# A change to a kernel

A Trainium2 kernel in raw Bass. Each change is traced through the code before it is run; then its result is given, and at the end why.

## The inputs

From the reference program:

~~~python
kernel_name = 'mk_adaln_ffn_d2_seqx_r2_8f540e'
~~~

The reference program's inputs, by name, type and shape:

~~~text
x: float32 [4, 1024, 1024]
fside_BxSxS_0: float32 [4, 1024, 1024]
cond_512: float32 [4, 256]
L0_cond_w: float32 [1024]
L0_cond_u: float32 [1024]
L0_ffn_weight: float32 [1024, 1024]
L0_ffn_scale_weight: float32 [1024]
L0_ffn_bias: float32 [1024]
L1_cond_w: float32 [1024]
L1_cond_u: float32 [1024]
L1_ffn_norm_w: float32 [1024]
L1_ffn_router_w: float32 [32, 1024]
L1_ffn_w1: float32 [32, 1024, 1024]
L1_ffn_w2: float32 [32, 512, 1024]
L1_ffn_sg: float32 [1024, 1024]
L1_ffn_su: float32 [1024, 1024]
L1_ffn_sd: float32 [1024, 1024]
~~~

## The kernel

This version passes the check below. Parts that the changes do not touch are left out, as marked.

~~~python
import concourse.bass as bass
from concourse import mybir
from contextlib import ExitStack
import numpy as np
BATCH, SEQ, CH, COND = 4, 1024, 1024, 256
EXPERTS, TOPK, INNER = 32, 4, 512
SHARED = 1024
P = 128
CB = CH // P
TOK = BATCH * SEQ
TT = TOK // P
BLOCKS = BATCH * CB
# ... lines 13 to 17 left out
UNITS_PER_HALF = BLOCKS // HALVES
# ... lines 19 to 23 left out
PUTS = 4
# ... lines 25 to 41 left out
def adaln_moe(nc, x_t, side_t, cond, w_all, u_all, lin_sb, norm_w, router_t, shared_w, expert_w, out):
# ... lines 43 to 46 left out
    ratio_dram = nc.dram_tensor("ratio_dram", (BLOCKS * P, SEQ), f32).ap()
    gated_dram = nc.dram_tensor("gated_dram", (BLOCKS * P, SEQ), f32).ap()
# ... lines 49 to 52 left out
    with ctx:
# ... lines 54 to 77 left out
        work = sb("work", part0 + 11 * HALF)
        K, X, EK, EKV, W, F, G, N = (work[:, i * SEQ:(i + 1) * SEQ] for i in range(8))
        side_of, x_of = (K, X), (X, K)
# ... lines 81 to 91 left out
        RESET, LG, CAND, INCL, SPARE = K, X, EK, F, G
        HOT = [b.bitcast(bf16)[:, i * SEQ:(i + 1) * SEQ] for b in (EKV, W) for i in range(2)]
# ... lines 94 to 105 left out
        decay = sb("decay", 2 * BLOCKS)
        uu = sb("uu", 2 * BLOCKS)
        open_part, past, edge, cap, low = (sb(name, 2 * BLOCKS) for name in ("open_part", "past", "edge", "cap", "low"))
# ... lines 109 to 115 left out
        before = sb("before", P, bf16)
# ... lines 117 to 119 left out
        neg_gain = sb("neg_gain", BLOCKS)
# ... lines 121 to 132 left out
        for name in (
            "k_in x_in ramp consts_in cond_in kc ek ekv euk h_fwd h_edge h_bwd h_all den g_ln g_inv nf n_edge nb "
# ... lines 135 to 138 left out
            "fill_set fill_out add_idx_set apart entry_ready listed_in slots_in cols_set w_hi w_lo w1_read w2_read "
# ... lines 140 to 154 left out
        def apart(eng):
            eng.sem_inc(s["apart"], 1)
        def wait(eng, name, value):
            if not (isinstance(value, int) and value <= 0):
                eng.wait_ge(s[name], value)
# ... lines 160 to 167 left out
        def final(h, which=HALVES - 1):
# ... lines 169 to 202 left out
        def with_halves(eng, unit, fill, tail, alone, weights=lambda: None):
            with eng.Fori(0, UNITS_PER_HALF - 1) as v:
                for par in range(2):
                    unit(2 * v + par, par, lambda i: alone(2 * v + par, i))
# ... lines 207 to 225 left out
        def _(sp):
# ... lines 227 to 236 left out
            def load_piece(h, k, step):
                for j in range(2):
                    wait(sp, "chunk" if j == 0 else "product", h * STEPS + (k - SLOTS + 1))
# ... lines 240 to 248 left out
            def load_cl(h, c):
                rows, cols = half_rows(h, c)
                if c < 2:
                    wait(sp, "c1", (h - 1) * CB + (CB - 2 + c + 1))
                else:
                    wait(sp, "c_lo", h * CB + (c - 1))
# ... lines 255 to 265 left out
            def load_xl(h, o):
                rows, cols = half_rows(h, o)
                wait(sp, "res", h * CB + (o - 1))
# ... lines 269 to 298 left out
            def unit(u, par, fill):
# ... lines 300 to 321 left out
                if isinstance(u, int) and u == 2 * UNITS_PER_HALF - 1:
                    return
                if i == 4:
                    load_raw(u + 1, 0)
                    load_raw(u + 1, 1)
                if i == 7:
                    load_raw(u + 1, 2)
                    load_raw(u + 1, 3)
            def weights():
                for m in range(4):
                    sp.wait_ge(split_sem[m], 8 * 16 + 1)
                for k, i in first_half[:AHEAD]:
                    load_piece(0, k, i)
            sp.wait_ge(s["prep"], 1)
            sp.dma_start(K, side_t[0:P, :]).then_inc(s["k_in"], 16)
            sp.wait_ge(s["gated"], 1)
            sp.dma_start(X, x_t[0:P, :]).then_inc(s["x_in"], 16)
            for m in range(4):
                load_raw(0, m)
            with_halves(sp, unit, fill, tail, alone, weights)
            def load_weights(j):
                for q in range(GROUPS):
                    sp.wait_ge(s["w_lo"], (j - 1) * PIECES + (2 * q + 3 if q < 4 else q + 6))
                    sp.dma_start(stage[:, q * GC:(q + 1) * GC],
                                 expert_w[ds((j * GROUPS + q) * P, P), :]).then_inc(w_in[q], 16)
            load_weights(1)
            with sp.Fori(2, EXPERTS) as j:
                load_weights(j)
        @block.gpsimd
        def _(pool):
            pool.memset(ident[:, :], 0.0).then_inc(s["masks"], 1)
            pool.memset(allb[:, :], 1.0).then_inc(s["masks"], 1)
            pool.memset(before[:, :], 1.0).then_inc(s["masks"], 1)
            pool.memset(ones[:, :], 1.0).then_inc(s["masks"], 1)
            pool.wait_ge(s["masks"], 4)
            pool.affine_select(out=ident[:, :], in_=ident[:, :], compare_op=ALU.not_equal, fill=1.0,
                               base=0, pattern=[[-1, P]], channel_multiplier=1).then_inc(s["masks"], 1)
            pool.affine_select(out=before[:, :], in_=before[:, :], compare_op=ALU.is_gt, fill=0.0,
                               base=0, pattern=[[1, P]], channel_multiplier=-1).then_inc(s["masks"], 1)
            pool.memset(neg_ident, 0.0).then_inc(s["masks"], 1)
            pool.wait_ge(s["masks"], 7)
            pool.affine_select(out=neg_ident, in_=neg_ident, compare_op=ALU.not_equal, fill=-1.0,
                               base=0, pattern=[[-1, P]], channel_multiplier=1).then_inc(s["masks"], 1)
            pool.iota(ramp[:, :], pattern=[[1, EXPERTS]], base=0, channel_multiplier=0).then_inc(s["ramp"], 1)
            pool.memset(no_slots, 0).then_inc(s["fill_set"], 1)
            pool.wait_ge(s["fill_set"], 1)
            pool.iota(no_slots.rearrange("p (c w) -> p c w", w=2)[:, :, 0], pattern=[[0, COLUMNS]],
                      base=TOK, channel_multiplier=1).then_inc(s["fill_set"], 1)
            pool.wait_ge(s["fill_set"], 2)
            pool.dma_start(slots_dram.rearrange("(p c) w -> p (c w)", p=P), no_slots).then_inc(s["fill_out"], 16)
            def gather_rows(g):
                at = pool.value_load(cols[0:1, ds(g, 1)], min_val=0, max_val=COLUMNS - 1)
                pool.tensor_copy(listed[:, ds(g * 2, 2)], slots[:, ds(at * 2, 2)]).then_inc(s["listed_in"], 1)
                pool.tensor_copy(row_idx[:, :], slots[:, ds(at * 2, 1)]).then_inc(s["row_idx_set"], 1)
                pool.wait_ge(s["listed_in"], g + 1)
                pool.wait_ge(s["row_idx_set"], g + 1)
                apart(pool)
                pool.indirect_dma_start(hx, None, rows_dram[:, :],
                                        bass.IndirectOffsetOnAxis(row_idx[:, :].bitcast(u32), 0)).then_inc(s["rows_in"], 16)
            def add_rows(g):
                pool.wait_ge(s["y_hi"], g + 2)
                pool.wait_ge(s["y_lo"], g + 2)
                pool.wait_ge(s["y_out"], 16 * (g + 1))
                pool.tensor_copy(add_idx[:, :], listed[:, ds(g * 2, 1)]).then_inc(s["add_idx_set"], 1)
                pool.wait_ge(s["add_idx_set"], g + 1)
                apart(pool)
                pool.indirect_dma_start(out[:, :], bass.IndirectOffsetOnAxis(add_idx[:, :].bitcast(u32), 0),
                                        y, None, compute_op=ALU.add).then_inc(s["y_out"], 16)
            def put_entries(t):
                par = t % PUTS
                if t >= PUTS:
                    pool.wait_ge(put_sem[par], t // PUTS * (16 * TOPK))
                for k in range(TOPK):
                    apart(pool)
                    pool.indirect_dma_start(slots_dram[:, :],
                                            bass.IndirectOffsetOnAxis(where[:, t * TOPK + k:t * TOPK + k + 1].bitcast(u32), 0),
                                            entry[:, 2 * (t * TOPK + k):2 * (t * TOPK + k) + 2], None).then_inc(put_sem[par], 16)
            def clip(u, par):
                pool.wait_ge(s["k_in"], (u + 1) * 16)
                wait(pool, "h_fwd", u * 2)
# ... lines 402 to 411 stand in the diff
            pool.iota(entry.rearrange("p (t k w) -> p t k w", k=TOPK, w=2)[:, :, :, 0],
                      pattern=[[P, TT], [0, TOPK]], base=0, channel_multiplier=1).then_inc(s["ramp"], 1)
            pool.iota(listed[:, 0:LIST_TILES], pattern=[[1, LIST_TILES]], base=0, channel_multiplier=0).then_inc(s["ramp"], 1)
            pool.wait_ge(s["ramp"], 3)
            pool.wait_ge(s["fill_out"], 16)
            pool.wait_ge(s["entry_ready"], 1)
            for t in range(EARLY):
                put_entries(t)
            pool.wait_ge(s["entry_ready"], 2)
            for t in range(EARLY, TT):
                put_entries(t)
            for q in range(PUTS):
                pool.wait_ge(put_sem[q], 16 * (TT // PUTS * TOPK))
            pool.wait_ge(s["res"], HALVES * CB)
            pool.dma_start(slots, slots_dram.rearrange("(p c) w -> p (c w)", p=P)).then_inc(s["slots_in"], 16)
            pool.wait_ge(s["zero_out"], 16)
            pool.wait_ge(s["z_out"], 16 * HALVES)
            pool.wait_ge(s["cols_set"], 1)
            pool.wait_ge(s["slots_in"], 16)
            gather_rows(0)
            pool.wait_ge(s["x_tr"], 1)
            gather_rows(1)
            tiles = pool.value_load(cuts[0:1, EXPERTS - 1:EXPERTS], min_val=EXPERTS - 1, max_val=ROUTED_TILES - 2) + 2
            pool.wait_ge(s["x_tr"], 2)
            gather_rows(2)
            pool.wait_ge(s["o_out"], 16 * HALVES * CB + 1)
            with pool.Fori(1, tiles) as g:
                pool.wait_ge(s["x_tr"], g + 2)
                gather_rows(g + 2)
                add_rows(g - 1)
            add_rows(tiles - 1)
            pool.wait_ge(s["rows_in"], (tiles + 2) * 16)
            pool.wait_ge(s["y_out"], (tiles + 1) * 16)
        @block.scalar
        def _(sc):
            sc.wait_ge(s["prep"], 1)
            sc.activation(tf[:, :], tf[:, :], ACT.Sigmoid).then_inc(s["prep_act"], 1)
            sc.wait_ge(s["cond_in"], 32)
            sc.activation(ww[:, :], ww[:, :], ACT.Exp).then_inc(s["prep_act"], 1)
            sc.wait_ge(s["prep_act"], 2)
            sc.activation(ww[:, :], ww[:, :], ACT.Exp, scale=-1.0).then_inc(s["prep_act"], 1)
            def sigmoid(place, src, steps, n, out_sem, bias=0.0):
                sc.activation(place, src, ACT.Exp, scale=-1.0, bias=bias).then_inc(s[steps], 1)
                sc.wait_ge(s[steps], n * 2 + 1)
                sc.activation(place, place, ACT.Ln, bias=ones[:, 0:1]).then_inc(s[steps], 1)
                sc.wait_ge(s[steps], n * 2 + 2)
                sc.activation(place, place, ACT.Exp, scale=-1.0).then_inc(s[out_sem], 1)
            def side_exp(u):
                sc.wait_ge(s["kc"], u + 1)
                sc.activation(EK, EK, ACT.Exp).then_inc(s["ek"], 1)
            def load_side(u, par):
                sc.wait_ge(s["gated"], u + 1)
                sc.dma_start(side_of[par], side_t[ds(u % BLOCKS * P, P), :]).then_inc(s["k_in"], 16)
            def load_x(u, par):
                sc.wait_ge(s["wv_done"], 2 * u)
                sc.dma_start(x_of[par], x_t[ds(u % BLOCKS * P, P), :]).then_inc(s["x_in"], 16)
            def unit(u, par, fill):
                fill(0)
                def edges(l):
                    at = ds(u + l * BLOCKS, 1)
                    sc.wait_ge(s["h_fwd"], u * 2 + l + 1)
                    apart(sc)
                    sc.activation(edge_in[:, 0:1], F[:, SEQ - 1:SEQ], ACT.Copy, scale=edge[:, at]).then_inc(s["h_edge"], 1)
                    sc.wait_ge(s["nf"], u * 2 + l + 1)
                    apart(sc)
                    sc.activation(edge_in[:, 1:2], G[:, SEQ - 1:SEQ], ACT.Copy, scale=edge[:, at]).then_inc(s["n_edge"], 1)
                def euk(l):
                    if l == 0:
                        sc.wait_ge(s["ratio"], u + 1)
                    else:
                        sc.wait_ge(s["gated_raw"], u + 1)
                    apart(sc)
                    sc.activation(W, side_of[par], ACT.Exp, bias=uu[:, ds(u + l * BLOCKS, 1)]).then_inc(s["euk"], 1)
                def inverse(l):
                    sc.wait_ge(s["den"], u * 2 + l + 1)
                    if l == 0:
                        sc.wait_ge(s["ratio_out"], u * 16 + 1)
                    else:
                        sc.wait_ge(s["gated_out"], (u + 1) * 16 + 1)
                    sc.activation(N, F, ACT.Ln).then_inc(s["g_ln"], 1)
                    if l == 1:
                        load_x(u + 1, 1 - par)
# ... lines 494 to 498 left out
                sigmoid(x_of[par], x_of[par], "sig_steps", u, "sig_x")
# ... lines 500 to 505 left out
                load_side(u + 1, 1 - par)
# ... lines 507 to 534 left out
            def silu(h, j):
                k = CB + 2 * j
                sc.wait_ge(s["product"], h * STEPS + (k + 1))
                wait(sc, "read_out", h * STEPS + k)
                sigmoid(SG, bank(k % 4), "silu_steps", h * CB + j, "silu_sig")
            def act_hi(h, j):
                sc.wait_ge(s["read_out"], scaled_gate(h, j) + 1)
                if j == 0:
                    wait(sc, "product", h * STEPS + CB)
# ... lines 544 to 552 left out
            def fill(h, i, first, prev, next_):
                if prev and i == 0:
                    act_hi(h - 1, CB - 1)
                if not before_all(h):
                    for o in range(CB):
                        if prev and i == step_d(o) + 3:
                            out_copy(h - 1, o)
                        if i == square_step(o):
                            sc.wait_ge(s["c1"], h * CB + (o + 1))
                            wait(sc, "sums", h * CB + o)
                            sc.activation(SQ, C1[o], ACT.Square).then_inc(s["sq"], 1)
                    for o in range(CB):
                        if i == step_l(o) + 1:
                            sc.wait_ge(s["read_out"], x_added(h, o, first))
                            wait(sc, "c1", h * CB + o)
# ... lines 568 to 632 left out
            sc.wait_ge(s["prep_act"], 4)
            sc.preload_act_table_set("natural_log_exp_and_others")
            sc.wait_ge(s["prep"], PREP + 3)
            sc.activation(past[:, :], open_part[:, :], ACT.Ln).then_inc(s["prep_act"], 1)
            sc.wait_ge(s["prep"], PREP + 8)
            side_exp(0)
            with_halves(sc, unit, fill, tail, alone)
            def split_weights(j, q, g):
                sc.wait_ge(s["w1_read"] if q < 4 else s["w2_read"],
                           (g - 1) * 4 + (q + 2) if q < 4 else (g - 1) * 2 + (q - 2))
                for part in parts(q):
                    split_part_hi(j, q, part)
            def silu(g, a):
                sc.wait_ge(s["w1_read"], g * 4 + 2 * a + 3)
                sc.wait_ge(s["a_tr"], g * 2 + 1)
                sc.activation(act[:, a * 256:a * 256 + 256], ps_h[:, a * 512:a * 512 + 256], ACT.Silu).then_inc(s["silu_done"], 1)
            def split_act(g, a):
                sc.wait_ge(s["a_tr"], g * 2 + a + 2)
                sc.activation(ahi[:, a * 256:a * 256 + 256], ps_at[a], ACT.Copy).then_inc(s["a_hi"], 1)
            def weigh(g):
                sc.wait_ge(s["w2_read"], g * 2 + 3)
                sc.wait_ge(s["y_out"], (g + 1) * 16)
                apart(sc)
                sc.activation(y[:, 0:512], ps_y[:, 0:512], ACT.Copy, scale=gain_of(g)).then_inc(s["y_hi"], 1)
            def opening(g):
                silu(g, 0)
                split_x(g + 1)
                silu(g, 1)
            def tile(g, j):
                if not (isinstance(g, int) and g < 2):
                    weigh(g - 2)
                split_act(g - 1, 0)
                split_act(g - 1, 1)
                silu(g, 0)
                split_x(g + 1)
                silu(g, 1)
            def head(g, j):
                for q in range(4):
                    split_weights(j, q, g)
                tile(g, j)
                split_weights(j, 4, g)
                split_weights(j, 5, g)
            def close(g):
                weigh(g - 1)
                split_act(g, 0)
                split_act(g, 1)
                weigh(g)
            expert_loop(sc, opening, head, tile, close)
        @block.vector
        def _(ve):
            ve.wait_ge(s["cond_in"], 32)
            ve.reduce_sum(tf[:, :], work[:, 0:BATCH * COND].rearrange("p (b d) -> p b d", b=BATCH),
                          axis=AX.X).then_inc(s["prep"], 1)
            ve.wait_ge(s["prep_act"], 3)
            ve.tensor_scalar(half_tf[:, :], tf[:, :], 0.5, 0.5, ALU.mult, ALU.add).then_inc(s["prep"], 1)
            for b in range(BATCH):
                ve.tensor_scalar(neg_gain[:, b * CB:(b + 1) * CB], tf[:, b:b + 1].to_broadcast([P, CB]), -0.2, -0.8,
                                 ALU.mult, ALU.add).then_inc(s["prep"], 1)
            ve.wait_ge(s["prep"], 2 + BATCH)
            for l in range(2):
                for b in range(BATCH):
                    ve.tensor_scalar(decay[:, l * BLOCKS + b * CB:l * BLOCKS + (b + 1) * CB], ww[:, l * CB:(l + 1) * CB],
                                     half_tf[:, b:b + 1], None, ALU.mult).then_inc(s["prep"], 1)
            ve.wait_ge(s["prep"], PREP)
            ve.wait_ge(s["consts_in"], 64)
            ve.tensor_scalar(open_part[:, :], decay[:, :], -1.0, 1.0, ALU.mult, ALU.add).then_inc(s["prep"], 1)
            ve.wait_ge(s["prep"], PREP + 1)
            ve.scalar_tensor_tensor(open_part[:, :], decay[:, :], 1.0, open_part[:, :], ALU.add, ALU.mult).then_inc(s["prep"], 1)
            ve.wait_ge(s["prep"], PREP + 2)
            ve.tensor_scalar(open_part[:, :], open_part[:, :], 1e-12, None, ALU.max).then_inc(s["prep"], 1)
            ve.wait_ge(s["prep"], PREP + 3)
            ve.reciprocal(low[:, :], open_part[:, :]).then_inc(s["prep"], 1)
            ve.wait_ge(s["prep"], PREP + 4)
            ve.tensor_tensor(edge[:, :], low[:, :], decay[:, :], ALU.mult).then_inc(s["prep"], 1)
            ve.tensor_scalar(cap[:, :], low[:, :], EXP30, None, ALU.mult).then_inc(s["prep"], 1)
            ve.wait_ge(s["prep"], PREP + 6)
            ve.tensor_scalar(low[:, :], low[:, :], 1e-8, None, ALU.mult).then_inc(s["prep"], 1)
            ve.wait_ge(s["prep_act"], 5)
            ve.tensor_tensor(uu[:, :], uu[:, :], past[:, :], ALU.subtract).then_inc(s["prep"], 1)
            ve.wait_ge(s["prep"], PREP + 8)
# ... lines 713 to 719 stand in the diff
                    at = ds(u + l * BLOCKS, 1)
                    d = decay[:, at].to_broadcast([P, SEQ])
                    ve.tensor_tensor_scan(F, d, EK, 0.0, ALU.mult, ALU.add).then_inc(s["h_fwd"], 1)
                    if l == 0:
                        ve.wait_ge(s["ekv"], u + 1)
                    ve.tensor_tensor_scan(G, d, EKV, 0.0, ALU.mult, ALU.add).then_inc(s["nf"], 1)
                    ve.wait_ge(s["h_fwd"], n + 1)
                    ve.wait_ge(s["h_edge"], n + 1)
                    ve.tensor_tensor_scan(F[:, ::-1], d, F[:, ::-1], edge_in[:, 0:1], ALU.mult, ALU.add).then_inc(s["h_bwd"], 1)
                    fill(4 * l + 1)
                    ve.wait_ge(s["euk"], n + 1)
                    ve.wait_ge(s["h_bwd"], n + 1)
                    ve.scalar_tensor_tensor(F, W, cap[:, at], F, ALU.min, ALU.add).then_inc(s["h_all"], 1)
                    ve.wait_ge(s["h_all"], n + 1)
                    ve.tensor_scalar(F, F, low[:, at], None, ALU.max).then_inc(s["den"], 1)
                    ve.scalar_tensor_tensor(W, W, cap[:, at], side_of[par], ALU.min, ALU.mult).then_inc(s["wv_done"], 1)
                    ve.wait_ge(s["nf"], n + 1)
                    ve.wait_ge(s["n_edge"], n + 1)
                    ve.tensor_tensor_scan(G[:, ::-1], d, G[:, ::-1], edge_in[:, 1:2], ALU.mult, ALU.add).then_inc(s["nb"], 1)
                    fill(4 * l + 2)
                    ve.wait_ge(s["nb"], n + 1)
                    ve.wait_ge(s["wv_done"], n + 1)
                    ve.tensor_tensor(G, G, W, ALU.add).then_inc(s["num"], 1)
                    fill(4 * l + 3)
                    ve.wait_ge(s["num"], n + 2)
                    ve.wait_ge(s["g_inv"], n + 1)
                    ve.wait_ge(s["den"], n + 1)
                    ve.tensor_tensor(W, F, N, ALU.mult).then_inc(s["newton1"], 1)
                    ve.wait_ge(s["newton1"], n + 1)
                    ve.scalar_tensor_tensor(W, W, 2.0, N, ALU.subtract, ALU.mult).then_inc(s["newton2"], 1)
                    ve.wait_ge(s["newton2"], n + 1)
                    ve.scalar_tensor_tensor(N, G, neg_gain[:, ds(u, 1)], W, ALU.mult, ALU.mult)\
                        .then_inc(s["gated_raw"] if l == 0 else s["ratio"], 1)
                    if l == 0:
                        ve.wait_ge(s["gated_raw"], u + 1)
                        ve.wait_ge(s["sig_x"], u + 1)
                        ve.tensor_tensor(N, N, x_of[par], ALU.mult).then_inc(s["gated"], 1)
                        fill(4)
            steps = [0]
            def done(instruction):
                steps[0] += 1
                instruction.then_inc(s["rt"], 1)
                ve.wait_ge(s["rt"], steps[0])
            te = lambda a: a.rearrange("p (t e) -> p t e", e=EXPERTS)
            per_e = lambda a, n: a.rearrange("p (o e) -> p o e", o=1).to_broadcast([P, n, EXPERTS])
            acc3 = acc[:, :].rearrange("p (t e) -> p t e", e=EXPERTS)
            tops3 = tops.rearrange("p (k t) -> p k t", k=TOPK)
            marks3 = marks.rearrange("p (k t) -> p k t", k=TOPK)
            entry4 = entry.bitcast(f32).rearrange("p (t k w) -> p t k w", k=TOPK, w=2)
            tiles_of = lambda t0, t1: slice(t0 * EXPERTS, t1 * EXPERTS)
            def rank(t0, t1, choices):
                n, at = t1 - t0, tiles_of(t0, t1)
                logits, cand = LG[:, at], CAND[:, at]
                by_t = lambda a: a.rearrange("p (t o) -> p t o", o=1).to_broadcast([P, n, EXPERTS])
                if choices[0] == 0:
                    done(ve.tensor_copy(te(logits), acc3[:, t0:t1, :]))
                for k in choices:
                    top, mark, hot = tops[:, k * TT + t0:k * TT + t1], marks[:, k * TT + t0:k * TT + t1], HOT[k][:, at]
                    done(ve.reduce_max(top, te(logits), axis=AX.X))
                    done(ve.tensor_tensor(te(cand), te(logits), by_t(top), ALU.is_equal))
                    done(ve.tensor_tensor(te(cand), te(cand), per_e(rev, n), ALU.mult))
                    done(ve.reduce_max(mark, te(cand), axis=AX.X))
                    done(ve.tensor_tensor(te(hot), te(cand), by_t(mark), ALU.is_equal))
                    done(ve.scalar_tensor_tensor(logits, hot, -1e30, logits, ALU.mult, ALU.add))
            def rank_start():
                ve.wait_ge(s["ratio_out"], 16 * BLOCKS + 1)
                ve.wait_ge(s["ramp"], 1)
                done(ve.tensor_copy(rampf, ramp[:, :]))
                done(ve.tensor_scalar(rev, rampf, -1.0, float(EXPERTS), ALU.mult, ALU.add))
                done(ve.tensor_scalar(ramp128, rampf, float(P), None, ALU.mult))
                done(ve.memset(RESET, 1.0))
                for t0, t1 in ((0, EARLY), (EARLY, TT)):
                    done(ve.memset(RESET[:, tiles_of(t0, t1)].rearrange("p (e t) -> p e t", t=t1 - t0)[:, :, 0:1], 0.0))
            def rank_end(t0, t1):
                n, at = t1 - t0, tiles_of(t0, t1)
                done(ve.tensor_copy(small[:, 0:n], tops[:, t0:t1]))
                ve.tensor_tensor(tops3[:, :, t0:t1], tops3[:, :, t0:t1],
                                 small[:, 0:n].rearrange("p (o t) -> p o t", o=1).to_broadcast([P, TOPK, n]),
                                 ALU.subtract).then_inc(s["rt_mask"], 1)
                done(ve.tensor_tensor(chosen[:, at], HOT[0][:, at], HOT[1][:, at], ALU.add))
# ... lines 800 to 932 left out
            def gated_up(h, j):
# ... lines 934 to 940 left out
                wait(ve, "a_lo_s", h * CB + j)
# ... lines 942 to 948 left out
            def split_z_lo(h, o):
                ve.wait_ge(s["z_hi"], h * CB + (o + 1))
                part = slice(o * HALF, (o + 1) * HALF)
                ve.tensor_tensor(zlo[:, part], Z[o % 2], zhi[:, part].bitcast(f32), ALU.subtract).then_inc(s["z_lo"], 1)
            def split_c_lo(h, c):
                ve.wait_ge(s["c_hi"], h * CB + (c + 1))
                part = slice(c * HALF, (c + 1) * HALF)
                ve.tensor_tensor(clo[:, part], RL[c % 2], chi[:, part].bitcast(f32), ALU.subtract).then_inc(s["c_lo"], 1)
            def down(h, o, k, hk):
                await_product(hk, k)
                if o == 0:
                    ve.wait_ge(s["a_lo_s"], (h + 1) * CB)
                ve.wait_ge(s["o_tr"], h * CB + (o + 1))
                ve.wait_ge(s["res"], h * CB + (o + 1))
                ve.tensor_tensor(OV, bank(k % 4), RES[:, o * HALF:(o + 1) * HALF], ALU.add).then_inc(s["read_out"], 1)
            def normalize(h):
                ve.wait_ge(s["sums"], h * CB + CB)
                ve.tensor_scalar(SQ, SUM_BANK, 1.0 / CH, 1e-6, ALU.mult, ALU.add).then_inc(s["mean"], 1)
                ve.wait_ge(s["r_exp"], h + 1)
                ve.wait_ge(s["mean"], h + 1)
                steps = h * 2
                ve.scalar_tensor_tensor(SG, R, -0.5, R, ALU.mult, ALU.mult).then_inc(s["newton_r"], 1)
                ve.wait_ge(s["newton_r"], steps + 1)
                ve.tensor_tensor(SG, SG, SQ, ALU.mult).then_inc(s["newton_r"], 1)
                ve.wait_ge(s["newton_r"], steps + 2)
                ve.scalar_tensor_tensor(R, SG, 1.5, R, ALU.add, ALU.mult).then_inc(s["r_set"], 1)
                ve.wait_ge(s["r_set"], h + 1)
                for o in range(CB):
                    if o < 2:
                        wait(ve, "l_tr", h)
                    else:
                        ve.wait_ge(s["z_lo"], h * CB + (o - 1))
                        ve.wait_ge(s["logits"], h * CB + (o - 1))
                    ve.scalar_tensor_tensor(Z[o % 2], C1[o], nrm[:, o:o + 1], R, ALU.mult, ALU.mult).then_inc(s["z"], 1)
                    if o:
                        split_z_lo(h, o - 1)
                split_z_lo(h, CB - 1)
            def fill(h, i, first, prev, next_):
                if prev and i == 0:
                    gated_up(h - 1, CB - 1)
                if prev and i == 1:
                    split_act_lo(h - 1, CB - 1)
                if not before_all(h):
                    for o in range(CB):
                        if i == step_l(o) + 2:
                            ve.wait_ge(s["sig1"], h * CB + (o + 1))
                            ve.wait_ge(rl_sem[o % 2], rl_arrived(h, o))
                            ve.tensor_tensor(C1[o], SG, RL[o % 2], ALU.mult).then_inc(s["c1"], 1)
                        if prev and i == step_d(o) + 1:
                            down(h - 1, o, number(step_d(o), False), h)
                        if i == step_l(o) + 1:
                            k = number(step_l(o), first)
                            await_product(h, k)
                            ve.wait_ge(xl_sem[o % 2], (h * (CB // 2) + (o // 2 + 1)) * 16)
                            ve.scalar_tensor_tensor(XL[o % 2], bank(k % 4), lsb[:, o:o + 1], XL[o % 2], ALU.mult, ALU.add)\
                                .then_inc(s["read_out"], 1)
                    for o in range(CB):
                        part = slice(o * HALF, (o + 1) * HALF)
                        if i == step_d(o) + 1:
                            if prev:
                                ve.wait_ge(s["read_out"], summed(h - 1, o))
                            ve.wait_ge(s["c1"], h * CB + (o + 1))
                            ve.scalar_tensor_tensor(RES[:, part], XL[o % 2], lsb[:, CB + o:CB + o + 1], C1[o],
                                                    ALU.add, ALU.add).then_inc(s["res"], 1)
                    if i == 2 * CB:
                        normalize(h)
                    if i == 2 * CB + 2:
                        ve.wait_ge(s["l_tr"], h + 1)
                        ve.tensor_copy(acc[:, ds(h * (HT * EXPERTS), HT * EXPERTS)].rearrange("p (t e) -> p t e", t=HT),
                                       Z_BANK.rearrange("p (t e) -> p t e", t=HT)[:, :, 0:EXPERTS]).then_inc(s["l_acc"], 1)
                    for j in range(CB - 1):
                        if i == step_g(j) + 2:
                            gated_up(h, j)
                        if i == step_g(j) + 3:
                            split_act_lo(h, j)
                if next_:
                    for c in range(CB):
                        if i == STEPS - CB + c:
                            split_c_lo(h + 1, c)
                if final(h, HALVES - 2) and i == 0:
                    ve.memset(SPARE, 0.0).then_inc(s["zero_set"], 1)
                    ve.wait_ge(s["ek"], BLOCKS + 1)
                    ve.wait_ge(s["x_in"], 16 * (BLOCKS + 1))
                if final(h, HALVES - 2):
                    route_early(i)
                if final(h):
                    route_last(i)
            def tail():
                gated_up(HALVES - 1, CB - 1)
                split_act_lo(HALVES - 1, CB - 1)
                for o in range(CB):
                    split_part_lo(0, o // 2, o % 2)
                    if o == CB - 1:
                        split_x(0)
                    down(HALVES - 1, o, o - CB, HALVES)
                for q in range(4, GROUPS):
                    split_part_lo(0, q, 0)
            def split_part_lo(j, q, i):
                part = parts(q)[i]
                ve.wait_ge(s["w_hi"], j * PIECES + (2 * q + i + 1 if q < 4 else q + 5))
                ve.tensor_tensor(wlo[q][:, part], staged(q, part), whi[q][:, part].bitcast(f32), ALU.subtract).then_inc(s["w_lo"], 1)
            def split_x(g):
                ve.wait_ge(s["x_hi"], g + 1)
                ve.tensor_tensor(xlo, ps_xt[:, :], xhi.bitcast(f32), ALU.subtract).then_inc(s["x_lo"], 1)
            ve.wait_ge(s["masks"], 8)
            with_halves(ve, unit, fill, tail, lambda u, i: None)
            def split_weights(j, q):
                for i in range(len(parts(q))):
                    split_part_lo(j, q, i)
            def gate_up(g, a):
                ve.wait_ge(s["silu_done"], g * 2 + a + 1)
                part = act[:, a * 256:a * 256 + 256]
                ve.tensor_tensor(part, ps_h[:, a * 512 + 256:a * 512 + 512], part, ALU.mult).then_inc(s["act_done"], 1)
            def split_act(g, a):
                ve.wait_ge(s["a_hi"], g * 2 + a + 1)
                ve.tensor_tensor(alo[:, a * 256:a * 256 + 256], ps_at[a], ahi[:, a * 256:a * 256 + 256].bitcast(f32),
                                 ALU.subtract).then_inc(s["a_lo"], 1)
            def weigh(g):
                ve.wait_ge(s["w2_read"], g * 2 + 3)
                ve.wait_ge(s["y_out"], (g + 1) * 16)
                ve.tensor_scalar(y[:, 512:1024], ps_y[:, 512:1024], gain_of(g), None, ALU.mult).then_inc(s["y_lo"], 1)
            def opening(g):
                gate_up(g, 0)
                split_x(g + 1)
                gate_up(g, 1)
            def tile(g, j):
                if not (isinstance(g, int) and g < 2):
                    weigh(g - 2)
                split_act(g - 1, 0)
                split_act(g - 1, 1)
                gate_up(g, 0)
                split_x(g + 1)
                gate_up(g, 1)
            def head(g, j):
                for q in range(4):
                    split_weights(j, q)
                tile(g, j)
                split_weights(j, 4)
                split_weights(j, 5)
            def close(g):
                weigh(g - 1)
                split_act(g, 0)
                split_act(g, 1)
                weigh(g)
            expert_loop(ve, opening, head, tile, close)
        @block.tensor
        def _(pe):
            pe.wait_ge(s["masks"], 8)
            pe.wait_ge(s["consts_in"], 64)
            with pe.Fori(0, 2 * UNITS_PER_HALF) as u:
                for m in range(4):
                    pe.wait_ge(s["split_hi"], u * 4 + (m + 1))
                    pe.wait_ge(s["split_lo"], u * 4 + (m + 1))
                    for j in range(2):
                        part = slice(j * HALF, (j + 1) * HALF)
                        pe.matmul(ps[m % 2][:, part], ident[:, :], raw_w[m][:, part], start=True, stop=False)
                        last = pe.matmul(ps[m % 2][:, part], neg_ident,
                                         split_w[m][:, 2 * j * HALF:(2 * j + 1) * HALF].bitcast(f32), start=False, stop=True)
                    last.then_inc(s["split_pe"], 1)
            pe.wait_ge(s["split_lo"], 2 * UNITS_PER_HALF * 4 + 2)
            def product(h, k, hi, lo, ready, at):
                wait(pe, "read_out", h * STEPS + (k - 3))
                for j in range(2):
                    pe.wait_ge(piece_sem[k % SLOTS][j], arrived(h, k))
                    chunk = piece[k % SLOTS][j]
                    for c in range(CB // 2 * j, CB // 2 * (j + 1)):
# ... lines 1115 to 1123 left out
            def square_sums(h, o):
                pe.wait_ge(s["sq"], h * CB + (o + 1))
                if o == 0:
                    wait(pe, "mean", h)
# ... lines 1128 to 1130 left out
            def by_token(h, o):
                pe.wait_ge(s["z"], h * CB + (o + 1))
                wait(pe, "z_copy", h * CB + o)
                if o == 0:
                    wait(pe, "l_acc", h)
                    wait(pe, "l_copy", h)
# ... lines 1137 to 1228 left out
            def transpose_act(g, a):
                pe.wait_ge(s["act_done"], g * 2 + a + 2)
                wait(pe, "a_lo", (g - 1) * 2 + a + 1)
# ... lines 1232 to 1289 left out
def kernel(x, fside_BxSxS_0, cond_512, L0_cond_w, L0_cond_u, L0_ffn_weight, L0_ffn_scale_weight, L0_ffn_bias,
# ... lines 1291 to 1296 left out
    blocks = lambda v: np.ascontiguousarray(a(v).transpose(0, 2, 1)).reshape(BLOCKS * P, SEQ)
# ... lines 1298 to 1325 left out
~~~

## The check

Each version is built for the chip and then run in the instruction-level simulator with its race detector on. The run must end, and the outputs must be finite and agree with the reference within bounds. A version can fail by a data race, a semaphore race, a deadlock, NaN or inf, wrong values, a read of memory that it has not written, or a refusal by the build. The simulator fills memory that was never written with NaN and refuses most reads of bytes that still belong to an earlier tile.

## Change 1, to the kernel above

~~~diff
--- before.py
+++ after.py
@@ -402,10 +402,18 @@
                 wait(pool, "ekv", u)
                 apart(pool)
                 pool.tensor_scalar(EK, side_of[par], 30.0, None, ALU.min).then_inc(s["kc"], 1)
+            def weigh_key(u, par):
+                pool.wait_ge(s["ek"], u + 1)
+                wait(pool, "nf", u * 2)
+                apart(pool)
+                pool.tensor_tensor(EKV, EK, side_of[par], ALU.mult).then_inc(s["ekv"], 1)
             clip(0, 0)
+            weigh_key(0, 0)
             with pool.Fori(0, BLOCKS // 2) as v:
                 clip(2 * v + 1, 1)
+                weigh_key(2 * v + 1, 1)
                 clip(2 * v + 2, 0)
+                weigh_key(2 * v + 2, 0)
             pool.wait_ge(s["zero_set"], 1)
             pool.dma_start(out[TOK:TOK + P, :], SPARE).then_inc(s["y_out"], 16)
             pool.wait_ge(s["rt_mask"], 1)
@@ -713,7 +721,6 @@
             def unit(u, par, fill):
                 fill(0)
                 ve.wait_ge(s["ek"], u + 1)
-                ve.tensor_tensor(EKV, EK, side_of[par], ALU.mult).then_inc(s["ekv"], 1)
                 ve.wait_ge(s["ratio"], u + 1)
                 for l in range(2):
                     n = u * 2 + l
~~~

### Trace

1. The diff, in order.
   - Hunk 1 (gpsimd): adds `weigh_key(u, par)`. It waits on `ek` at u+1 and `nf` at 2u, reads EK and `side_of[par]`, writes EKV and increments `ekv`. It is called after `clip(0, 0)` and after both clips of the `BLOCKS // 2` loop.
   - Hunk 2 (vector): removes the product into EKV and its `ekv` increment. The `ek` and `ratio` waits stay.

2. Legality. `pool.tensor_tensor(EKV, EK, side_of[par], ALU.mult)` uses three slices of `work`, which `sb` makes and DMAs fill, so this is SBUF. The Trainium skill bars GpSimd from PSUM only, and elementwise products are allowed there. All three slices are SEQ wide.

3. Is EK ready at `weigh_key(0, 0)`? `clip(0, 0)` raises `kc` to 1, `side_exp(0)` waits for it and raises `ek` to 1, and the pool waits for `ek` >= 1. The `nf` wait at 0 is skipped by `wait`. The consumer still has `ve.wait_ge(s["ekv"], u + 1)` at l == 0 ahead of the G scan, so the new cross-engine read is covered; l == 1 follows it on the same queue.

4. Is EKV overwritten too early? For u = 1 the pool waits for `nf` >= 2, which both G scans of unit 0 raise. For u = 16 it waits for 32, for u = 31 for 62. Closed by `wait(pool, "nf", u * 2)`.

5. Can EK be overwritten under a reader? `clip(1, 1)` waits for `h_fwd` >= 2 and `ekv` >= 1, so both F scans and the pool's own product are complete.

6. Can `side_of[par]` be reloaded under the product? `load_x(u + 1, 1 - par)` targets `x_of[1 - par]`, the same slice as `side_of[par]`. It waits for `wv_done` >= 2u+2. The vector engine issues that l = 1 product only after waiting for `ekv` >= u+1 at l = 0, so the pool's read is complete. This ordering covers units 0 to 31.

7. Does the loop close a cycle? `weigh_key(u+1)` needs `ek` = u+2 and `nf` = 2u+2; the latter comes from unit u, which needs only `ekv` = u+1. `clip(u+1)` precedes `weigh_key(u+1)` on the queue and feeds `side_exp`. No cycle appears in the printed lines. `ekv` has one incrementing engine, whose next clip waits for it.

8. Last trip. BLOCKS = 4 * 8 = 32, so v = 15 calls `clip(31, 1)`, `weigh_key(31, 1)`, `clip(32, 0)`, `weigh_key(32, 0)`. Unit 32 does not exist. Formerly `ekv` ended at 32; now it goes to 33. `weigh_key(32, 0)` waits for `ek` >= 33 and `nf` >= 64. Both arrive: the vector engine's own `ve.wait_ge(s["ek"], BLOCKS + 1)` shows `ek` reaches 33. So a surplus product runs, reading EK and K and writing EKV.

9. Who else uses those slices then? `RESET, LG, CAND, INCL, SPARE = K, X, EK, F, G`, and HOT[0] and HOT[1] are bitcasts of EKV. In `fill`, at `final(h, HALVES - 2)`, the vector engine waits for `ek` >= 33 and `x_in` >= 16 * 33, then calls `route_early(i)`. `rank_start` waits for `ratio_out` and `ramp` >= 1, then does `ve.memset(RESET, 1.0)` on K. `rank` writes CAND (EK) and HOT[k] (EKV).

10. Does anything order the surplus product before those writes? The `ek` = 33 wait covers `clip(32)` and the scalar exponential, but that same value is what releases `weigh_key(32)`. `x_in` and `ratio_out` come from DMAs that do not wait for `ekv` 33 in any printed line. `ramp` >= 1 is met by the iota before all clips. No printed vector wait names `ekv` at 33. The pool's next step, `pool.wait_ge(s["zero_set"], 1)`, follows the product but sends nothing back before the memset. The body of `route_early` is left out; the printed `rank_start` and `rank` carry no such wait.

11. Consequence: the pool's read of K against the memset of RESET, its read of EK against the write of CAND, and its write of EKV against the write of HOT[0] are unordered pairs. The Trainium skill states that engines run in parallel and synchronize only through semaphores, so queue positions on two engines give no order.

12. Weighing: units 0 to 31 are properly guarded, and no hang or illegal operand was found. The surplus trip for u = 32 leaves accesses unordered with the routing stage on every schedule in the happens-before sense; corrupted HOT values would be only a possible later effect. The forecast is a data race on K, EK or EKV.

Verdict before the run: it fails with a data race (chance of passing: 7 in 100).

### Result

The version failed with a data race.

~~~text
RaceCondition: Single-core race (core 0)
WRITE(work) without proper synchronization with prior op READ(work) which is Pool instruction #83, but this WRITE is only synchronized with Pool instructions through #82.
Prior Instruction I-1553 :  PL TensorTensor out=[dt.float32@work_set+3072:[[17920, 128], [1, 1024]]] in=[dt.float32@work_set+2048:[[17920, 128], [1, 1024]], dt.float32@work_set:[[17920, 128], [1, 1024]]] op=AluOpType.mult  update:S[ekv]++1
Current Instruction I-6339 : DVE Memset wait:S[rt]>=3 out=[dt.float32@work_set:[[17920, 128], [1, 1024]]] mode=Const constant=1065353216  update:S[rt]++1
  Fil
~~~

## Trying a fix

Steps 8 to 11 found this fault. Pool instruction #83, I-1553, is `weigh_key(32, 0)`, reading K (`work_set`) and EK; I-6339 is `rank_start`'s `ve.memset(RESET, 1.0)` on K. The message is cut after that. Repair: drop only the surplus product, and keep `clip(32, 0)` for `ek` 33.

~~~diff
--- before.py
+++ after.py
@@ -410,9 +410,12 @@
             clip(0, 0)
             weigh_key(0, 0)
-            with pool.Fori(0, BLOCKS // 2) as v:
+            with pool.Fori(0, BLOCKS // 2 - 1) as v:
                 clip(2 * v + 1, 1)
                 weigh_key(2 * v + 1, 1)
                 clip(2 * v + 2, 0)
                 weigh_key(2 * v + 2, 0)
+            clip(BLOCKS - 1, 1)
+            weigh_key(BLOCKS - 1, 1)
+            clip(BLOCKS, 0)
             pool.wait_ge(s["zero_set"], 1)
             pool.dma_start(out[TOK:TOK + P, :], SPARE).then_inc(s["y_out"], 16)
~~~

The shortened loop covers units 1 to 30, and the peeled lines cover 31 and the surplus clip. `ekv` ends at 32, which the last consumer and `clip(32, 0)` both wait for, while `kc` and `ek` still reach 33. No pool read of K or EK and no write of EKV then stays unordered before routing. The remaining risk is a left-out alias or a wait on the old final count; both look unlikely. Chance of passing: 92 in 100.

The patched version passed the check.

The run confirms that peeling the last trip and dropping `weigh_key(32, 0)` removes the race; the patched version was not run on a chip. The patch cures the fault. It adds no wait and gives up only a product that no unit consumes; the 32 real products stay on the pool, and `clip(BLOCKS, 0)` still leads to `ek` at 33. The try guessed that no left-out line waits for `ekv` at 33.

## Why change 1 failed

A wait orders only what came before the increment that satisfies it. The value 33 of `ek` releases the surplus product, so it cannot show that product complete. Before the change the product into EKV stood on the vector engine's own queue, once per unit, and the pool's last access to K and EK in its block loop was `clip(32, 0)`, which `ek` at 33 does cover.

On a chip, the Trainium skill says engines run in parallel and only semaphores order them, so the hazard is real: a late product could write EKV over HOT data or spoil the routing. Whether the timing ever falls so is not run.

The trace in hindsight. Steps 8 to 10 decided it, and they hold. The message names the K pair of step 11; the EK and EKV pairs are not named, but the patched version drops the one product behind all three. Recounted: 4 * 8 = 32 blocks, `ek` 33, `nf` 64 from the two scans of each of 32 units, `x_in` 16 * 33. In the patched version 1 + 2 * 15 + 1 = 32 products bring `ekv` to 32. Step 10 noted that the body of `route_early` is left out; the result settles that no wait there protected the memset.

To carry over. When work moves to another engine's loop that runs one trip past the last unit, check whether the surplus trip touches buffers reused afterwards, and whether the reuser waits for that instruction's own increment, or for one that can come only after the instruction is complete, and not merely for the one that releases it.
